# Top-k-masked SwiGLU projection gated by a routed mixture of experts

A Trainium2 kernel in Tile, and a series of changes to it. Each change is traced through the code, then its result is given.

`quick_path` normalises 1024 tokens in eight 128-row tiles, transposes them into `xnT`, and forms the gate rows `S[t]` and their magnitudes `A[t]`. For each group of four tiles a `Search` takes four counting steps towards a cut with about `AIM` = 691.5 of the 1376 magnitudes below it; `last` then counts exactly and takes the eight largest below the cut. Two shared experts and two gathered routed experts give the output gate, and `finish` transposes the masked rows, projects them down and stores `out`. Tagged pool slots and tracked reads and writes order the engines; all eight PSUM banks serve one tag, `mm`. `bad` collects every row or routing outcome the quick path cannot handle, and its total sets `flag`, under which `tc.If(v > 0)` runs the complete `general_path`.

## The inputs

The reference program's inputs, by name, type and shape:

~~~text
L0_attn_x: float32 [4, 256, 512]
L0_attn_w_gate: float32 [1376, 512]
L0_attn_w_up: float32 [1376, 512]
L0_attn_w_down: float32 [512, 1376]
L0_ffn_router_w: float32 [512, 16]
L0_ffn_router_b: float32 [16]
L0_ffn_router_bias: float32 [16]
L0_ffn_ew1: float32 [16, 512, 128]
L0_ffn_eb1: float32 [16, 128]
L0_ffn_ew2: float32 [16, 512, 128]
L0_ffn_eb2: float32 [16, 128]
L0_ffn_ew3: float32 [16, 128, 512]
L0_ffn_eb3: float32 [16, 512]
L0_ffn_sw1: float32 [512, 256]
L0_ffn_sb1: float32 [256]
L0_ffn_sw2: float32 [512, 256]
L0_ffn_sb2: float32 [256]
L0_ffn_sw3: float32 [256, 512]
L0_ffn_sb3: float32 [512]
~~~

## The kernel

This version passes the check below.

~~~python
from contextlib import ExitStack
import concourse.bass as bass
import concourse.tile as tile
from concourse import mybir
from concourse.bass import ts
from concourse.masks import make_identity
from concourse._compat import with_exitstack
F32 = mybir.dt.float32
F16 = mybir.dt.float16
BF16 = mybir.dt.bfloat16
I32 = mybir.dt.int32
AF = mybir.ActivationFunctionType
ALU = mybir.AluOpType
AX = mybir.AxisListType
PSUM = bass.MemoryType.PSUM
DRAM = bass.MemoryType.DRAM
P = 128
H = 512
HC = H // P
I = 1376
IC = (I + P - 1) // P
K_DROP = I // 2
N_TOK = 1024
HALF = 512
TPH = HALF // P
E = 16
NG = 4
EPG = E // NG
NCH = E + 2
EPS = 1e-5
NEG = -3.0e38
COLS = [(0, 512), (512, 512), (1024, I - 1024)]
AIM = K_DROP + 3.5
C0 = 0.78
DENS = 0.6135
NEAR = 3.6**2
GAINS = (1.0, 1.0, 0.5, 0.5)
ROW_BUFS = 5
SLOTS = 2
GW = I + E
@with_exitstack
def general_path(
    ctx: ExitStack,
    tc: tile.TileContext,
    x: bass.AP,
    wg: bass.AP,
    wu: bass.AP,
    wd: bass.AP,
    wexp: bass.AP,
    bcols: bass.AP,
    b3: bass.AP,
    rw: bass.AP,
    rb: bass.AP,
    rbias: bass.AP,
    out: bass.AP,
):
    nc = tc.nc
    const = ctx.enter_context(tc.tile_pool(name="const", bufs=1))
    big = ctx.enter_context(tc.tile_pool(name="big", bufs=1))
    rows = ctx.enter_context(tc.tile_pool(name="rows", bufs=1))
    work = ctx.enter_context(tc.tile_pool(name="work", bufs=2))
    small = ctx.enter_context(tc.tile_pool(name="small", bufs=2))
    route = ctx.enter_context(tc.tile_pool(name="route", bufs=1))
    dram = ctx.enter_context(tc.tile_pool(name="dram", bufs=2, space=DRAM))
    ps = ctx.enter_context(tc.tile_pool(name="ps", bufs=4, space=PSUM))
    ps_y = ctx.enter_context(tc.tile_pool(name="ps_y", bufs=4, space=PSUM))
    def psum(name):
        return ps.tile([P, 512], F32, tag="mm", name=name)
    NT = N_TOK // P
    x_sb = big.tile([P, NT, H], F32, tag="x", name="x_sb")
    for t in range(NT):
        nc.sync.dma_start(x_sb[:, t, :], x[ts(t, P), :])
    wg_sb = big.tile([P, HC, I], F32, tag="wg", name="wg_sb")
    for c in range(HC):
        nc.sync.dma_start(wg_sb[:, c, :], wg[ts(c, P), :])
    rw_sb = const.tile([P, HC, E], F32, tag="rw", name="rw_sb")
    nc.gpsimd.dma_start(rw_sb, rw)
    rb_sb = const.tile([P, E], F32, tag="rb", name="rb_sb")
    nc.gpsimd.dma_start(rb_sb, rb.partition_broadcast(P))
    rbias_sb = const.tile([P, E], F32, tag="rbias", name="rbias_sb")
    nc.gpsimd.dma_start(rbias_sb, rbias.partition_broadcast(P))
    bcols_sb = const.tile([P, 2 * NCH], F32, tag="bcols", name="bcols_sb")
    nc.gpsimd.dma_start(bcols_sb, bcols)
    b3_sb = const.tile([E + 1, H], F32, tag="b3", name="b3_sb")
    nc.gpsimd.dma_start(b3_sb, b3)
    wu_sb = big.tile([P, HC, I], F32, tag="wu", name="wu_sb")
    wd_sb = big.tile([P, IC, H], F32, tag="wd", name="wd_sb")
    def load_down_weights():
        for c in range(HC):
            nc.gpsimd.dma_start(wu_sb[:, c, :], wu[ts(c, P), :])
        full = I // P
        nc.gpsimd.dma_start(
            wd_sb[:, :full, :], wd[: full * P, :].rearrange("(c p) h -> p c h", p=P)
        )
        nc.gpsimd.dma_start(wd_sb[: I - full * P, full, :], wd[full * P :, :])
    ident = const.tile([P, P], F32, tag="ident", name="ident")
    make_identity(nc, ident)
    eps_sb = const.tile([P, 1], F32, tag="eps", name="eps_sb")
    nc.vector.memset(eps_sb, EPS)
    order = const.tile([P, E], F32, tag="order", name="order")
    nc.gpsimd.iota(
        order, [[-1, E]], base=E, channel_multiplier=0, allow_small_or_imprecise_dtypes=True
    )
    ones = const.tile([P, I], BF16, tag="ones", name="ones")
    nc.gpsimd.memset(ones, 1.0)
    xnT = big.tile([P, HC, N_TOK], F32, tag="xnT", name="xnT")
    mv = const.tile([P, NT, 2], F32, tag="mv", name="mv")
    rstd = const.tile([P, NT], F32, tag="rstd", name="rstd")
    def layernorm(half):
        t0 = half * TPH
        for t in range(t0, t0 + TPH):
            st = small.tile([P, 6], F32, tag="st", name=f"st{t}")
            nc.vector.bn_stats(st, x_sb[:, t, :])
            nc.vector.bn_aggr(mv[:, t, :], st)
        r = rstd[:, t0 : t0 + TPH]
        var = mv[:, t0 : t0 + TPH, 1]
        ve = small.tile([P, TPH], F32, tag="ve", name=f"ve{half}")
        nc.vector.tensor_single_scalar(ve, var, EPS, ALU.add)
        sd = small.tile([P, TPH], F32, tag="sd", name=f"sd{half}")
        nc.scalar.activation(sd, var, AF.Sqrt, bias=eps_sb)
        r0 = small.tile([P, TPH], F32, tag="r0", name=f"r0_{half}")
        nc.vector.reciprocal(r0, sd)
        q = small.tile([P, TPH], F32, tag="q", name=f"q{half}")
        nc.vector.tensor_mul(q, r0, r0)
        nc.vector.tensor_mul(q, q, ve)
        nc.vector.tensor_scalar(q, q, -0.5, 1.5, ALU.mult, ALU.add)
        nc.vector.tensor_mul(r, r0, q)
        for t in range(t0, t0 + TPH):
            xn = work.tile([P, H], F32, tag="h", name=f"xn{t}", bufs=3)
            nc.vector.tensor_scalar(
                xn, x_sb[:, t, :], mv[:, t, 0:1], rstd[:, t : t + 1], ALU.subtract, ALU.mult
            )
            pt = psum(f"pt{t}")
            for c in range(HC):
                nc.tensor.transpose(pt[:, ts(c, P)], xn[:, ts(c, P)], ident)
            nc.scalar.copy(xnT[:, :, ts(t, P)], pt.rearrange("p (c n) -> p c n", c=HC))
    def bc(ap, n):
        return ap.unsqueeze(2).to_broadcast([P, TPH, n])
    def top2(v, n, tag):
        w = order[:, E - n :].unsqueeze(1).to_broadcast([P, TPH, n])
        marks = []
        for step in range(2):
            m = route.tile([P, TPH], F32, tag="tm", name=f"tm{tag}{step}")
            nc.vector.tensor_reduce(m, v, AX.X, ALU.max)
            pr = route.tile([P, TPH, n], F32, tag=f"pr{n}", name=f"pr{tag}{step}")
            nc.vector.tensor_tensor(pr, v, bc(m, n), ALU.is_equal)
            nc.vector.tensor_tensor(pr, pr, w, ALU.mult)
            f = route.tile([P, TPH], F32, tag="tf", name=f"tf{tag}{step}")
            nc.vector.tensor_reduce(f, pr, AX.X, ALU.max)
            oh = route.tile([P, TPH, n], F32, tag=f"oh{n}_{step}", name=f"oh{tag}{step}")
            nc.vector.tensor_tensor(oh, pr, bc(f, n), ALU.is_equal)
            marks.append(oh)
            if step == 0:
                v2 = route.tile([P, TPH, n], F32, tag=f"v2{n}", name=f"v2{tag}")
                nc.vector.scalar_tensor_tensor(v2, oh, NEG, v, ALU.mult, ALU.add)
                v = v2
        both = route.tile([P, TPH, n], F32, tag=f"both{n}", name=f"both{tag}")
        nc.vector.tensor_add(both, marks[0], marks[1])
        return both
    def router(half):
        t0 = half * TPH
        pl = psum(f"pl{half}")
        lv = pl[:, : TPH * E].rearrange("p (t e) -> p t e", t=TPH)
        for j in range(TPH):
            for c in range(HC):
                nc.tensor.matmul(
                    lv[:, j, :],
                    xnT[:, c, ts(t0 + j, P)],
                    rw_sb[:, c, :],
                    start=(c == 0),
                    stop=(c == HC - 1),
                )
        lg = route.tile([P, TPH, E], F32, tag="lg", name=f"lg{half}")
        nc.vector.tensor_tensor(
            lg, lv, rb_sb.unsqueeze(1).to_broadcast([P, TPH, E]), ALU.add
        )
        mx = route.tile([P, TPH], F32, tag="mx", name=f"mx{half}")
        nc.vector.tensor_reduce(mx, lg, AX.X, ALU.max)
        nc.vector.tensor_tensor(lg, lg, bc(mx, E), ALU.subtract)
        sc = route.tile([P, TPH, E], F32, tag="sc", name=f"sc{half}")
        nc.scalar.activation(sc, lg, AF.Exp)
        sm = route.tile([P, TPH], F32, tag="sm", name=f"sm{half}")
        nc.vector.tensor_reduce(sm, sc, AX.X, ALU.add)
        nc.vector.reciprocal(sm, sm)
        nc.vector.tensor_tensor(sc, sc, bc(sm, E), ALU.mult)
        nc.vector.tensor_tensor(
            sc, sc, rbias_sb.unsqueeze(1).to_broadcast([P, TPH, E]), ALU.add
        )
        gm = route.tile([P, TPH, NG], F32, tag="gm", name=f"gm{half}")
        nc.vector.tensor_reduce(
            gm, sc.rearrange("p t (g e) -> p t g e", g=NG), AX.X, ALU.max
        )
        keep = top2(gm, NG, f"g{half}")
        nc.vector.tensor_scalar(keep, keep, -1.0, -NEG, ALU.add, ALU.mult)
        mk = route.tile([P, TPH, E], F32, tag="mk", name=f"mk{half}")
        nc.vector.tensor_tensor(
            mk.rearrange("p t (g e) -> p (t g) e", g=NG),
            sc.rearrange("p t (g e) -> p (t g) e", g=NG),
            keep.rearrange("p t g -> p (t g)").unsqueeze(2).to_broadcast([P, TPH * NG, EPG]),
            ALU.add,
        )
        gate = top2(mk, E, f"e{half}")
        nc.vector.tensor_mul(gate, gate, sc)
        pg = psum(f"pg{half}")
        for j in range(TPH):
            nc.tensor.transpose(pg[:E, ts(j, P)], gate[:, j, :], ident)
        gT = small.tile([E + 1, HALF], F32, tag="gT", name=f"gT{half}")
        nc.vector.memset(gT, 1.0)
        nc.vector.tensor_copy(gT[:E, :], pg[:E, :])
        gd = dram.tile([E, HALF], F32, tag="gd", name=f"gd{half}")
        nc.sync.dma_start(gd, gT[:E, :])
        return gT, gd
    def gate_proj(t):
        s = rows.tile([P, I], F32, tag="s", name=f"s{t}", bufs=5)
        a = rows.tile([P, I], F32, tag="a", name=f"a{t}", bufs=4)
        for lo, n in COLS:
            pz = psum(f"pz{t}_{lo}")
            for c in range(HC):
                nc.tensor.matmul(
                    pz[:, :n],
                    xnT[:, c, ts(t, P)],
                    wg_sb[:, c, lo : lo + n],
                    start=(c == 0),
                    stop=(c == HC - 1),
                )
            nc.scalar.activation(s[:, lo : lo + n], pz[:, :n], AF.Silu)
        nc.vector.tensor_single_scalar(
            a.bitcast(I32), s.bitcast(I32), 0x7FFFFFFF, ALU.bitwise_and
        )
        return s, a
    class Search:
        def __init__(self, tiles, on_act, name):
            self.tiles, self.on_act, self.name = tiles, on_act, name
            self.cand = small.tile([P, len(tiles)], I32, tag=f"cand{on_act}", name=f"cand{name}")
            nc.vector.memset(self.cand.bitcast(F32), 2.0)
            self.bit = 30
        def count(self, i, cnt, c):
            junk = work.tile([P, I], BF16, tag="junk_d", name=f"jd{self.name}_{i}", bufs=1)
            nc.vector.tensor_scalar(
                junk, self.tiles[i], c, None, ALU.is_lt, ALU.add, accum_out=cnt
            )
        def step(self):
            b = self.bit
            if b < 0:
                return
            self.bit -= 1
            n = len(self.tiles)
            cnt = small.tile([P, n], F32, tag=f"cnt{self.on_act}", name=f"cnt{self.name}_{b}")
            cf = self.cand.bitcast(F32)
            for i in range(n):
                if self.on_act:
                    junk = work.tile([P, I], BF16, tag="junk_a", name=f"ja{self.name}_{b}_{i}", bufs=1)
                    nc.scalar.activation(
                        junk,
                        self.tiles[i],
                        AF.Sign,
                        bias=cf[:, i : i + 1],
                        scale=-1.0,
                        accum_out=cnt[:, i : i + 1],
                    )
                else:
                    self.count(i, cnt[:, i : i + 1], cf[:, i : i + 1])
            most = float(2 * (K_DROP - 1) - I if self.on_act else K_DROP - 1)
            flip = small.tile([P, n], I32, tag=f"flip{self.on_act}", name=f"flip{self.name}_{b}")
            nc.vector.tensor_scalar(flip, cnt, most, float(2**b), ALU.is_gt, ALU.mult)
            if b:
                nc.vector.scalar_tensor_tensor(
                    self.cand, flip, 1 << (b - 1), self.cand, ALU.bitwise_or, ALU.bitwise_xor
                )
            else:
                nc.vector.tensor_tensor(self.cand, self.cand, flip, ALU.bitwise_xor)
        def finish(self):
            while self.bit >= 0:
                self.step()
            n = len(self.tiles)
            if self.on_act:
                one = small.tile([P, n], I32, tag="one", name=f"one{self.name}")
                nc.vector.memset(one, 1)
                nxt = small.tile([P, n], I32, tag="nxt", name=f"nxt{self.name}")
                nc.vector.tensor_tensor(nxt, self.cand, one, ALU.add)
                cnt = small.tile([P, n], F32, tag="cntx", name=f"cntx{self.name}")
                for i in range(n):
                    self.count(i, cnt[:, i : i + 1], nxt.bitcast(F32)[:, i : i + 1])
                up = small.tile([P, n], I32, tag="up", name=f"up{self.name}")
                nc.vector.tensor_single_scalar(up, cnt, float(K_DROP - 1), ALU.is_le)
                nc.vector.tensor_tensor(self.cand, self.cand, up, ALU.add)
            return self.cand.bitcast(F32)
    def drop_smallest(t, s, a, thr):
        junk = work.tile([P, I], BF16, tag="junk_d", name=f"jl{t}", bufs=1)
        below = small.tile([P, 1], F32, tag="below", name=f"below{t}")
        nc.vector.tensor_scalar(junk, a, thr, None, ALU.is_lt, ALU.add, accum_out=below)
        nc.vector.tensor_single_scalar(below, below, float(-K_DROP), ALU.add)
        eq = work.tile([P, I], F16, tag="eq", name=f"eq{t}", bufs=1)
        nc.vector.tensor_scalar(eq, a, thr, None, ALU.is_equal)
        run = work.tile([P, I], F16, tag="run", name=f"run{t}", bufs=1)
        nc.vector.tensor_tensor_scan(run, ones, eq, below, ALU.mult, ALU.add)
        nc.vector.scalar_tensor_tensor(eq, run, 0.0, eq, ALU.is_gt, ALU.mult)
        nc.vector.scalar_tensor_tensor(run, a, thr, eq, ALU.is_gt, ALU.max)
        nc.gpsimd.tensor_tensor(s, s, run, ALU.mult)
    def load_expert(half, e):
        w = work.tile([P, 3 * H], F32, tag="wexp", name=f"wexp{half}_{e}")
        nc.sync.dma_start(w, wexp[e])
        return w
    def moe(half, gT, gd, each):
        cols = slice(half * HALF, (half + 1) * HALF)
        y = []
        for j in range(TPH):
            py = ps_y.tile([P, H], F32, tag="y", name=f"py{half}_{j}")
            nc.tensor.matmul(py, gT[:, ts(j, P)], b3_sb, start=True, stop=False)
            y.append(py)
        def up(e):
            w = load_expert(half, e)
            gb = None
            if e < E:
                gb = work.tile([P, HALF], F32, tag="gb", name=f"gb{half}_{e}", bufs=3)
                nc.sync.dma_start(gb, gd[e].partition_broadcast(P))
            pa, pb = psum(f"pa{half}_{e}"), psum(f"pb{half}_{e}")
            for k, pk in enumerate((pa, pb)):
                for c in range(HC):
                    nc.tensor.matmul(
                        pk,
                        w[:, k * H + c * P : k * H + (c + 1) * P],
                        xnT[:, c, cols],
                        start=(c == 0),
                        stop=(c == HC - 1),
                    )
            h = work.tile([P, HALF], F32, tag="h", name=f"h{half}_{e}", bufs=3)
            nc.scalar.activation(h, pa, AF.Silu, bias=bcols_sb[:, e : e + 1])
            nc.vector.scalar_tensor_tensor(
                h, pb, bcols_sb[:, NCH + e : NCH + e + 1], h, ALU.add, ALU.mult
            )
            if gb is not None:
                nc.gpsimd.tensor_tensor(h, h, gb, ALU.mult)
            return w, h
        def down(e, w, h):
            for j in range(TPH):
                nc.tensor.matmul(
                    y[j], h[:, ts(j, P)], w[:, 2 * H :], start=False, stop=(e == NCH - 1)
                )
        prev = None
        for e in range(NCH):
            cur = up(e)
            each(e)
            if prev is not None:
                down(e - 1, *prev)
            prev = cur
        down(NCH - 1, *prev)
        g = []
        for j in range(TPH):
            gj = work.tile([P, H], F32, tag="g", name=f"g{half}_{j}", bufs=TPH)
            nc.scalar.activation(gj, y[j], AF.Silu)
            g.append(gj)
        return g
    def up_down(t, s, g):
        for lo, n in COLS:
            pu = psum(f"pu{t}_{lo}")
            for c in range(HC):
                nc.tensor.matmul(
                    pu[:, :n],
                    xnT[:, c, ts(t, P)],
                    wu_sb[:, c, lo : lo + n],
                    start=(c == 0),
                    stop=(c == HC - 1),
                )
            nc.vector.tensor_mul(s[:, lo : lo + n], s[:, lo : lo + n], pu[:, :n])
        sT = work.tile([P, IC, P], F32, tag="sT", name=f"sT{t}", bufs=1)
        for c0 in range(0, IC, 4):
            n = min(4, IC - c0)
            pt = psum(f"ps{t}_{c0}")
            for c in range(c0, c0 + n):
                w = min(P, I - c * P)
                nc.tensor.transpose(pt[:w, ts(c - c0, P)], s[:, c * P : c * P + w], ident)
            full = min(n, I // P - c0)
            nc.scalar.copy(
                sT[:, c0 : c0 + full, :],
                pt[:, : full * P].rearrange("p (c n) -> p c n", c=full),
            )
            if full < n:
                w = I - (c0 + full) * P
                nc.scalar.copy(sT[:w, c0 + full, :], pt[:w, ts(full, P)])
        po = psum(f"po{t}")
        for c in range(IC):
            w = min(P, I - c * P)
            nc.tensor.matmul(
                po, sT[:w, c, :], wd_sb[:w, c, :], start=(c == 0), stop=(c == IC - 1)
            )
        nc.vector.tensor_mul(g, po, g)
        nc.gpsimd.tensor_tensor(g, g, x_sb[:, t, :], ALU.add)
        nc.sync.dma_start(out[ts(t, P), :], g)
    for half in range(2):
        layernorm(half)
    load_down_weights()
    routed = [router(half) for half in range(2)]
    S, A = {}, {}
    def half_moe(half):
        t0 = half * TPH
        searches = [
            Search([A[t0], A[t0 + 1]], False, f"d{half}"),
            Search([A[t0 + 2], A[t0 + 3]], True, f"a{half}"),
        ]
        def each(e):
            if e < E:
                for _ in range(2):
                    for q in searches:
                        q.step()
            elif e == E:
                for i, q in enumerate(searches):
                    thr = q.finish()
                    for k in range(2):
                        t = t0 + 2 * i + k
                        drop_smallest(t, S[t], A[t], thr[:, k : k + 1])
        return moe(half, *routed[half], each)
    for t in range(TPH):
        S[t], A[t] = gate_proj(t)
    g0 = half_moe(0)
    for j in range(TPH):
        up_down(j, S[j], g0[j])
        S[TPH + j], A[TPH + j] = gate_proj(TPH + j)
    g1 = half_moe(1)
    for j in range(TPH):
        up_down(TPH + j, S[TPH + j], g1[j])
@with_exitstack
def quick_path(
    ctx: ExitStack,
    tc: tile.TileContext,
    x: bass.AP,
    wg: bass.AP,
    wu: bass.AP,
    wd: bass.AP,
    wexp: bass.AP,
    bcols: bass.AP,
    b3: bass.AP,
    rw: bass.AP,
    rb: bass.AP,
    rbias: bass.AP,
    out: bass.AP,
    flag: bass.AP,
):
    nc = tc.nc
    NT = N_TOK // P
    const = ctx.enter_context(tc.tile_pool(name="const", bufs=1))
    big = ctx.enter_context(tc.tile_pool(name="big", bufs=1))
    rows = ctx.enter_context(tc.tile_pool(name="rows", bufs=1))
    work = ctx.enter_context(tc.tile_pool(name="work", bufs=2))
    small = ctx.enter_context(tc.tile_pool(name="small", bufs=2))
    route = ctx.enter_context(tc.tile_pool(name="route", bufs=1))
    dram = ctx.enter_context(tc.tile_pool(name="dram", bufs=1, space=DRAM))
    ps = ctx.enter_context(tc.tile_pool(name="ps", bufs=8, space=PSUM))
    def psum(name):
        return ps.tile([P, 512], F32, tag="mm", name=name)
    def load_x(t, again=""):
        xt = work.tile([P, H], F32, tag="x", name=f"x{again}{t}", bufs=4)
        nc.sync.dma_start(xt, x[ts(t, P), :])
        return xt
    wg_sb = big.tile([P, IC * H], F32, tag="wgd", name="wg_sb")[:, : HC * GW].rearrange(
        "p (c n) -> p c n", c=HC
    )
    wg_v = wg.rearrange("(c p) n -> p c n", p=P)
    def load_wg(k):
        lo, n = COLS[k]
        nc.sync.dma_start(wg_sb[:, :, lo : lo + n], wg_v[:, :, lo : lo + n])
    X = {0: load_x(0)}
    load_wg(0)
    for t in range(1, 4):
        X[t] = load_x(t)
    load_wg(1)
    nc.sync.dma_start(wg_sb[:, :, I:], rw)
    load_wg(2)
    rb_sb = const.tile([P, E], F32, tag="rb", name="rb_sb")
    nc.gpsimd.dma_start(rb_sb, rb.partition_broadcast(P))
    rbias_sb = const.tile([P, E], F32, tag="rbias", name="rbias_sb")
    nc.gpsimd.dma_start(rbias_sb, rbias.partition_broadcast(P))
    bcols_sb = const.tile([P, 2 * NCH], F32, tag="bcols", name="bcols_sb")
    nc.gpsimd.dma_start(bcols_sb, bcols)
    b3_sb = const.tile([E + 1, H], F32, tag="b3", name="b3_sb")
    nc.gpsimd.dma_start(b3_sb, b3)
    ident = const.tile([P, P], F32, tag="ident", name="ident")
    make_identity(nc, ident)
    eps_sb = const.tile([P, 1], F32, tag="eps", name="eps_sb")
    nc.vector.memset(eps_sb, EPS)
    ones = const.tile([P, P], F32, tag="ones", name="ones")
    nc.gpsimd.memset(ones, 1.0)
    def iota(n, step, base, mult, name):
        v = const.tile([P, n], F32, tag=name, name=name)
        nc.gpsimd.iota(
            v, [[step, n]], base=base, channel_multiplier=mult, allow_small_or_imprecise_dtypes=True
        )
        return v
    order = iota(E, -1, E, 0, "order")
    iota8 = iota(8, 1, K_DROP, 0, "iota8")
    rowid = iota(3, 1, 3 * P * E, 3, "rowid")
    expid = iota(1, 0, E, 0, "expid")
    xnT = big.tile([P, HC, N_TOK], F32, tag="xnT", name="xnT")
    mv = const.tile([P, NT, 2], F32, tag="mv", name="mv")
    rstd = const.tile([P, NT], F32, tag="rstd", name="rstd")
    def layernorm(t0, n):
        for t in range(t0, t0 + n):
            st = small.tile([P, 6], F32, tag="st", name=f"st{t}")
            nc.vector.bn_stats(st, X[t])
            nc.vector.bn_aggr(mv[:, t, :], st)
        r = rstd[:, t0 : t0 + n]
        var = mv[:, t0 : t0 + n, 1]
        ve = small.tile([P, n], F32, tag="ve", name=f"ve{t0}")
        nc.vector.tensor_single_scalar(ve, var, EPS, ALU.add)
        sd = small.tile([P, n], F32, tag="sd", name=f"sd{t0}")
        nc.scalar.activation(sd, var, AF.Sqrt, bias=eps_sb)
        r0 = small.tile([P, n], F32, tag="r0", name=f"r0_{t0}")
        nc.vector.reciprocal(r0, sd)
        q = small.tile([P, n], F32, tag="q", name=f"q{t0}")
        nc.vector.tensor_mul(q, r0, r0)
        nc.vector.tensor_mul(q, q, ve)
        nc.vector.tensor_scalar(q, q, -0.5, 1.5, ALU.mult, ALU.add)
        nc.vector.tensor_mul(r, r0, q)
        for t in range(t0, t0 + n):
            xn = work.tile([P, H], F32, tag="xn", name=f"xn{t}")
            nc.vector.tensor_scalar(
                xn, X[t], mv[:, t, 0:1], rstd[:, t : t + 1], ALU.subtract, ALU.mult
            )
            pt = psum(f"pt{t}")
            for c in range(HC):
                nc.tensor.transpose(pt[:, ts(c, P)], xn[:, ts(c, P)], ident)
            nc.scalar.copy(xnT[:, :, ts(t, P)], pt.rearrange("p (c n) -> p c n", c=HC))
    lg = route.tile([P, NT, E], F32, tag="lg", name="lg")
    asum = const.tile([P, NT], F32, tag="asum", name="asum")
    S, A = {}, {}
    def gate(t, k):
        lo, n = COLS[k]
        w = n + E if k == 2 else n
        if k == 0:
            S[t] = rows.tile([P, I], F32, tag=f"s{t}", name=f"s{t}")
        pz = psum(f"pz{t}_{lo}")
        for c in range(HC):
            nc.tensor.matmul(
                pz[:, :w],
                xnT[:, c, ts(t, P)],
                wg_sb[:, c, lo : lo + w],
                start=(c == 0),
                stop=(c == HC - 1),
            )
        nc.scalar.activation(S[t][:, lo : lo + n], pz[:, :n], AF.Silu)
        if k == 2:
            nc.vector.tensor_tensor(lg[:, t, :], pz[:, n : n + E], rb_sb, ALU.add)
    def absolute(t):
        A[t] = row(f"a{t}")[:, :I]
        nc.scalar.activation(A[t], S[t], AF.Abs, accum_out=asum[:, t : t + 1])
    def row(name):
        return rows.tile([P, IC * P], F32, tag="row", name=name, bufs=ROW_BUFS)
    bad = const.tile([P, NT + 1], F32, tag="bad", name="bad")
    class Search:
        def __init__(self, t0, n, on_dve):
            self.t0, self.n, self.on_dve = t0, n, on_dve
            self.c = small.tile([P, n], F32, tag="c", name=f"c{t0}")
            mean = asum[:, t0 : t0 + n]
            nc.vector.tensor_single_scalar(self.c, mean, C0 / I, ALU.mult)
            self.slope = small.tile([P, n], F32, tag="slope", name=f"slope{t0}")
            nc.vector.tensor_single_scalar(self.slope, mean, -1.0 / (DENS * I * I), ALU.mult)
        def step(self, k):
            t0, n = self.t0, self.n
            d = small.tile([P, n], F32, tag="d", name=f"d{t0}_{k}")
            for i in range(n):
                c, cnt = self.c[:, i : i + 1], d[:, i : i + 1]
                if i < self.on_dve:
                    junk = work.tile([P, I], BF16, tag="junk_d", name=f"jd{t0}_{k}_{i}", bufs=1)
                    nc.vector.tensor_scalar(
                        junk, A[t0 + i], c, None, ALU.is_lt, ALU.add, accum_out=cnt
                    )
                else:
                    junk = work.tile([P, I], BF16, tag="junk_a", name=f"ja{t0}_{k}_{i}", bufs=1)
                    nc.scalar.activation(
                        junk, A[t0 + i], AF.Sign, bias=c, scale=-1.0, accum_out=cnt
                    )
            if self.on_dve:
                dd = d[:, : self.on_dve]
                nc.vector.tensor_single_scalar(dd, dd, -AIM, ALU.add)
            da = d[:, self.on_dve :]
            nc.vector.tensor_scalar(da, da, 0.5, I / 2 - AIM, ALU.mult, ALU.add)
            m = small.tile([P, n], F32, tag="m", name=f"m{t0}_{k}")
            nc.vector.tensor_mul(m, d, d)
            nc.vector.scalar_tensor_tensor(m, m, NEAR, self.slope, ALU.is_gt, ALU.mult)
            nc.vector.scalar_tensor_tensor(d, d, GAINS[k], m, ALU.mult, ALU.mult)
            nc.vector.tensor_add(self.c, self.c, d)
        def last(self, i0, i1):
            t0, n = self.t0, self.n
            if i0 == 0:
                self.cnt = small.tile([P, n], F32, tag="cnt", name=f"cnt{t0}")
                self.v = small.tile([P, n, 8], F32, tag="v", name=f"v{t0}")
            for i in range(i0, i1):
                w = rows.tile([P, I], F32, tag="w", name=f"w{t0 + i}")
                nc.vector.tensor_scalar(
                    w, A[t0 + i], self.c[:, i : i + 1], None, ALU.is_lt, ALU.add,
                    accum_out=self.cnt[:, i : i + 1],
                )
                nc.vector.scalar_tensor_tensor(
                    w, A[t0 + i], self.c[:, i : i + 1], A[t0 + i], ALU.is_lt, ALU.mult
                )
                nc.vector.max(self.v[:, i, :], w)
        def thresholds(self):
            t0, n = self.t0, self.n
            def b8(ap):
                return ap.unsqueeze(2).to_broadcast([P, n, 8])
            hit = small.tile([P, n, 8], F32, tag="hit", name=f"hit{t0}")
            nc.vector.tensor_tensor(
                hit, iota8.unsqueeze(1).to_broadcast([P, n, 8]), b8(self.cnt), ALU.is_equal
            )
            nc.vector.tensor_mul(hit, hit, self.v)
            self.thr = small.tile([P, n], F32, tag="thr", name=f"thr{t0}")
            nc.vector.tensor_reduce(self.thr, hit, AX.X, ALU.add)
            nc.vector.tensor_tensor(hit, self.v, b8(self.thr), ALU.is_gt)
            over = small.tile([P, n], F32, tag="over", name=f"over{t0}")
            nc.vector.tensor_reduce(over, hit, AX.X, ALU.add)
            nc.vector.scalar_tensor_tensor(
                over, over, float(K_DROP), self.cnt, ALU.add, ALU.is_equal
            )
            nc.vector.scalar_tensor_tensor(over, self.thr, 0.0, over, ALU.is_gt, ALU.mult)
            nc.vector.tensor_scalar(bad[:, t0 : t0 + n], over, -1.0, 1.0, ALU.mult, ALU.add)
        def mask(self, i):
            t = self.t0 + i
            nc.vector.scalar_tensor_tensor(
                S[t], A[t], self.thr[:, i : i + 1], S[t], ALU.is_gt, ALU.mult
            )
    def expert_tiles(name):
        w12 = work.tile([P, 2 * H], F32, tag="w12", name=f"w12{name}")
        w3 = work.tile([P, H], F32, tag="w3", name=f"w3{name}", bufs=4)
        return w12, w3
    def bc(ap, n):
        return ap.unsqueeze(2).to_broadcast([P, NT, n])
    def top2(v, n, tag):
        w = order[:, E - n :].unsqueeze(1).to_broadcast([P, NT, n])
        marks = []
        for step in range(2):
            m = route.tile([P, NT], F32, tag="tm", name=f"tm{tag}{step}")
            nc.vector.tensor_reduce(m, v, AX.X, ALU.max)
            pr = route.tile([P, NT, n], F32, tag=f"pr{n}", name=f"pr{tag}{step}")
            nc.vector.tensor_tensor(pr, v, bc(m, n), ALU.is_equal)
            nc.vector.tensor_tensor(pr, pr, w, ALU.mult)
            f = route.tile([P, NT], F32, tag="tf", name=f"tf{tag}{step}")
            nc.vector.tensor_reduce(f, pr, AX.X, ALU.max)
            oh = route.tile([P, NT, n], F32, tag=f"oh{n}_{step}", name=f"oh{tag}{step}")
            nc.vector.tensor_tensor(oh, pr, bc(f, n), ALU.is_equal)
            marks.append(oh)
            if step == 0:
                v2 = route.tile([P, NT, n], F32, tag=f"v2{n}", name=f"v2{tag}")
                nc.vector.scalar_tensor_tensor(v2, oh, NEG, v, ALU.mult, ALU.add)
                v = v2
        both = route.tile([P, NT, n], F32, tag=f"both{n}", name=f"both{tag}")
        nc.vector.tensor_add(both, marks[0], marks[1])
        return both
    def scores():
        mx = route.tile([P, NT], F32, tag="mx", name="mx")
        nc.vector.tensor_reduce(mx, lg, AX.X, ALU.max)
        nc.vector.tensor_tensor(lg, lg, bc(mx, E), ALU.subtract)
        sc = route.tile([P, NT, E], F32, tag="sc", name="sc")
        nc.scalar.activation(sc, lg, AF.Exp)
        sm = route.tile([P, NT], F32, tag="sm", name="sm")
        nc.vector.tensor_reduce(sm, sc, AX.X, ALU.add)
        nc.vector.reciprocal(sm, sm)
        nc.vector.tensor_tensor(sc, sc, bc(sm, E), ALU.mult)
        nc.vector.tensor_tensor(
            sc, sc, rbias_sb.unsqueeze(1).to_broadcast([P, NT, E]), ALU.add
        )
        return sc
    def choose():
        sc = scores()
        gm = route.tile([P, NT, NG], F32, tag="gm", name="gm")
        nc.vector.tensor_reduce(
            gm, sc.rearrange("p t (g e) -> p t g e", g=NG), AX.X, ALU.max
        )
        keep = top2(gm, NG, "g")
        nc.vector.tensor_scalar(keep, keep, -1.0, -NEG, ALU.add, ALU.mult)
        mk = route.tile([P, NT, E], F32, tag="mk", name="mk")
        nc.vector.tensor_tensor(
            mk.rearrange("p t (g e) -> p (t g) e", g=NG),
            sc.rearrange("p t (g e) -> p (t g) e", g=NG),
            keep.rearrange("p t g -> p (t g)").unsqueeze(2).to_broadcast([P, NT * NG, EPG]),
            ALU.add,
        )
        return sc, top2(mk, E, "e")
    def fetch(sc, both):
        pc = psum("pc")
        nc.tensor.matmul(
            pc[:, : NT * E], ones, both.rearrange("p t e -> p (t e)"), start=True, stop=True
        )
        use = route.tile([P, E], F32, tag="use", name="use")
        nc.vector.tensor_reduce(
            use, pc[:, : NT * E].rearrange("p (t e) -> p e t", t=NT), AX.X, ALU.add
        )
        nc.vector.scalar_tensor_tensor(use, use, 0.0, order, ALU.is_gt, ALU.mult)
        first = route.tile([P, 8], F32, tag="first", name="first")
        nc.vector.max(first, use)
        nc.vector.tensor_single_scalar(
            bad[:, NT : NT + 1], first[:, SLOTS : SLOTS + 1], 0.0, ALU.is_gt
        )
        back = route.tile([P, SLOTS], F32, tag="back", name="back")
        nc.vector.tensor_single_scalar(back, first[:, :SLOTS], -3.0 * P, ALU.mult)
        wrow = route.tile([P, SLOTS, 3], I32, tag="wrow", name="wrow")
        for j in range(SLOTS):
            nc.vector.tensor_scalar(wrow[:, j, :], rowid, back[:, j : j + 1], None, ALU.add)
        grow = route.tile([P, SLOTS], I32, tag="grow", name="grow")
        nc.vector.tensor_scalar(
            grow, first[:, :SLOTS], -1.0, expid[:, 0:1], ALU.mult, ALU.add
        )
        gates = both
        nc.vector.tensor_mul(gates, both, sc)
        gT = route.tile([E + 1, N_TOK], F32, tag="gT", name="gT")
        nc.vector.memset(gT, 1.0)
        for half in range(2):
            pg = psum(f"pg{half}")
            for j in range(4):
                nc.tensor.transpose(pg[:E, ts(j, P)], gates[:, 4 * half + j, :], ident)
            nc.vector.tensor_copy(gT[:E, ts(half, 512)], pg[:E, :])
        gd = dram.tile([E, N_TOK], F32, tag="gd", name="gd")
        nc.sync.dma_start(gd, gT[:E, :])
        slots = []
        for j in range(SLOTS):
            w = expert_tiles(f"slot{j}")
            for k, part in enumerate((w[0][:, :H], w[0][:, H:], w[1])):
                nc.gpsimd.indirect_dma_start(
                    out=part,
                    out_offset=None,
                    in_=wexp.rearrange("e p (k h) -> (e p k) h", k=3),
                    in_offset=bass.IndirectOffsetOnAxis(ap=wrow[:, j, k : k + 1], axis=0),
                )
            gb = rows.tile([P, N_TOK], F32, tag=f"gb{j}", name=f"gb{j}")
            nc.gpsimd.indirect_dma_start(
                out=gb,
                out_offset=None,
                in_=gd,
                in_offset=bass.IndirectOffsetOnAxis(ap=grow[:, j : j + 1], axis=0),
            )
            mark = route.tile([P, E], F32, tag="mark", name=f"mark{j}")
            nc.vector.tensor_scalar(mark, use, first[:, j : j + 1], None, ALU.is_equal)
            b = route.tile([P, 2], F32, tag=f"bs{j}", name=f"bs{j}")
            for k in range(2):
                tmp = route.tile([P, E], F32, tag="btmp", name=f"btmp{j}{k}")
                nc.vector.scalar_tensor_tensor(
                    tmp, bcols_sb[:, k * NCH : k * NCH + E], 1.0, mark, ALU.mult, ALU.mult,
                    accum_out=b[:, k : k + 1],
                )
            slots.append((w, b[:, 0:1], b[:, 1:2], gb))
        return gT, slots
    def up(t):
        for lo, n in COLS:
            pu = psum(f"pu{t}_{lo}")
            for c in range(HC):
                nc.tensor.matmul(
                    pu[:, :n],
                    xnT[:, c, ts(t, P)],
                    wu_sb[:, c, lo : lo + n],
                    start=(c == 0),
                    stop=(c == HC - 1),
                )
            nc.vector.tensor_mul(S[t][:, lo : lo + n], S[t][:, lo : lo + n], pu[:, :n])
    def expert(name, w, b1, b2, gb):
        h = rows.tile([P, N_TOK], F32, tag=f"h{name}", name=f"h{name}")
        for half in range(2):
            cols = ts(half, 512)
            pa, pb = psum(f"pa{name}_{half}"), psum(f"pb{name}_{half}")
            for k, pk in enumerate((pa, pb)):
                for c in range(HC):
                    nc.tensor.matmul(
                        pk,
                        w[0][:, k * H + c * P : k * H + (c + 1) * P],
                        xnT[:, c, cols],
                        start=(c == 0),
                        stop=(c == HC - 1),
                    )
            nc.scalar.activation(h[:, cols], pa, AF.Silu, bias=b1)
            nc.vector.scalar_tensor_tensor(h[:, cols], pb, b2, h[:, cols], ALU.add, ALU.mult)
            if gb is not None:
                nc.gpsimd.tensor_tensor(h[:, cols], h[:, cols], gb[:, cols], ALU.mult)
        return w[1], h
    def finish(t, gT, ex):
        xt = load_x(t, "r")
        py = psum(f"py{t}")
        nc.tensor.matmul(py, gT[:, ts(t, P)], b3_sb, start=True, stop=False)
        for i, (w, h) in enumerate(ex):
            nc.tensor.matmul(
                py, h[:, ts(t, P)], w, start=False, stop=(i == len(ex) - 1)
            )
        g = work.tile([P, H], F32, tag="xn", name=f"g{t}")
        nc.scalar.activation(g, py, AF.Silu)
        s = S[t]
        sT = row(f"sT{t}").rearrange("p (c n) -> p c n", c=IC)
        for c0 in range(0, IC, 4):
            n = min(4, IC - c0)
            pt = psum(f"ps{t}_{c0}")
            for c in range(c0, c0 + n):
                w = min(P, I - c * P)
                nc.tensor.transpose(pt[:w, ts(c - c0, P)], s[:, c * P : c * P + w], ident)
            full = min(n, I // P - c0)
            nc.scalar.copy(
                sT[:, c0 : c0 + full, :],
                pt[:, : full * P].rearrange("p (c n) -> p c n", c=full),
            )
            if full < n:
                w = I - (c0 + full) * P
                nc.scalar.copy(sT[:w, c0 + full, :], pt[:w, ts(full, P)])
        po = psum(f"po{t}")
        for c in range(IC):
            w = min(P, I - c * P)
            nc.tensor.matmul(
                po, sT[:w, c, :], wd_sb[:w, c, :], start=(c == 0), stop=(c == IC - 1)
            )
        nc.vector.tensor_mul(g, po, g)
        nc.gpsimd.tensor_tensor(g, g, xt, ALU.add)
        nc.sync.dma_start(out[ts(t, P), :], g)
    layernorm(0, 2)
    layernorm(2, 2)
    for t in range(4, NT):
        X[t] = load_x(t)
    shared = []
    for e in range(E, NCH):
        w = expert_tiles(f"shared{e}")
        nc.sync.dma_start(w[0], wexp[e, :, : 2 * H])
        nc.sync.dma_start(w[1], wexp[e, :, 2 * H :])
        shared.append((w, bcols_sb[:, e : e + 1], bcols_sb[:, NCH + e : NCH + e + 1], None))
    wu_sb = big.tile([P, HC, I], F32, tag="wu", name="wu_sb")
    wu_v = wu.rearrange("(c p) n -> p c n", p=P)
    for lo, n in COLS:
        nc.sync.dma_start(wu_sb[:, :, lo : lo + n], wu_v[:, :, lo : lo + n])
    for k in range(3):
        for t in range(4):
            gate(t, k)
    layernorm(4, 4)
    for t in range(4):
        absolute(t)
    qa = Search(0, 4, 2)
    for t in range(4, NT):
        for k in range(3):
            gate(t, k)
        qa.step(t - 4)
    wd_sb = big.tile([P, IC * H], F32, tag="wgd", name="wd_sb").rearrange(
        "p (c n) -> p c n", c=IC
    )
    full = I // P
    nc.sync.dma_start(
        wd_sb[:, :full, :], wd[: full * P, :].rearrange("(c p) h -> p c h", p=P)
    )
    nc.sync.dma_start(wd_sb[: I - full * P, full, :], wd[full * P :, :])
    chosen = choose()
    ex = [expert("s0", *shared[0])]
    gT, routed = fetch(*chosen)
    qa.last(0, 4)
    qa.thresholds()
    ex.append(expert("s1", *shared[1]))
    for t in range(4):
        qa.mask(t)
        absolute(4 + t)
        up(t)
    qb = Search(4, 4, 0)
    for t in range(4, NT):
        qb.step(t - 4)
        up(t)
    ex.append(expert("r0", *routed[0]))
    qb.last(0, 2)
    ex.append(expert("r1", *routed[1]))
    qb.last(2, 4)
    qb.thresholds()
    for t in range(NT):
        if t < 4:
            qb.mask(t)
        finish(t, gT, ex)
    worst = small.tile([P, 1], F32, tag="worst", name="worst")
    nc.vector.tensor_reduce(worst, bad, AX.X, ALU.add)
    pf = psum("pf")
    nc.tensor.matmul(pf[:1, :1], worst, ones[:, 0:1], start=True, stop=True)
    nc.vector.tensor_single_scalar(flag[:1, :], pf[:1, :1], 0.0, ALU.is_gt)
def swiglu_topk_gated_by_moe_kernel(
    tc: tile.TileContext,
    x: bass.AP,
    wg: bass.AP,
    wu: bass.AP,
    wd: bass.AP,
    wexp: bass.AP,
    bcols: bass.AP,
    b3: bass.AP,
    rw: bass.AP,
    rb: bass.AP,
    rbias: bass.AP,
    out: bass.AP,
):
    nc = tc.nc
    args = (x, wg, wu, wd, wexp, bcols, b3, rw, rb, rbias, out)
    with ExitStack() as keep:
        pool = keep.enter_context(tc.tile_pool(name="flag", bufs=1))
        flag = pool.tile([P, 1], I32, tag="flag", name="flag")
        quick_path(tc, *args, flag)
        v = nc.values_load(flag[0:1, 0:1], min_val=0, max_val=1)
        with tc.If(v > 0):
            general_path(tc, *args)
def _layout(inputs):
    import numpy as np
    a = {k: np.asarray(v) for k, v in inputs.items()}
    def experts(routed, shared):
        sh = shared.reshape(H, 2, P).transpose(1, 0, 2)
        w = np.concatenate([routed, sh], 0)
        return w.reshape(NCH, HC, P, P).transpose(0, 2, 1, 3).reshape(NCH, P, H)
    w3 = np.concatenate([a["L0_ffn_ew3"], a["L0_ffn_sw3"].reshape(2, P, H)], 0)
    wexp = np.concatenate(
        [
            experts(a["L0_ffn_ew1"], a["L0_ffn_sw1"]),
            experts(a["L0_ffn_ew2"], a["L0_ffn_sw2"]),
            w3,
        ],
        2,
    )
    bcols = np.concatenate(
        [
            a["L0_ffn_eb1"],
            a["L0_ffn_sb1"].reshape(2, P),
            a["L0_ffn_eb2"],
            a["L0_ffn_sb2"].reshape(2, P),
        ],
        0,
    ).T
    arrays = {
        "x": a["L0_attn_x"].reshape(N_TOK, H),
        "wg": a["L0_attn_w_gate"].T,
        "wu": a["L0_attn_w_up"].T,
        "wd": a["L0_attn_w_down"].T,
        "wexp": wexp,
        "bcols": bcols,
        "b3": np.concatenate([a["L0_ffn_eb3"], a["L0_ffn_sb3"][None]], 0),
        "rw": a["L0_ffn_router_w"].reshape(HC, P, E).transpose(1, 0, 2),
        "rb": a["L0_ffn_router_b"],
        "rbias": a["L0_ffn_router_bias"],
    }
    return {k: np.ascontiguousarray(v) for k, v in arrays.items()}
def kernel(**inputs):
    import concourse.bacc as _bacc
    import concourse.tile as _tile
    from concourse import mybir as _mybir
    from concourse.bass_utils import run_bass_kernel_spmd as _run
    nc = _bacc.Bacc("TRN2", target_bir_lowering=False, num_devices=1)
    arrays, args = {}, []
    for name, a in _layout(inputs).items():
        arrays[f"in_{name}_dram"] = a
        args.append(
            nc.dram_tensor(f"in_{name}_dram", a.shape, _mybir.dt.from_np(a.dtype), kind="ExternalInput").ap()
        )
    args.append(nc.dram_tensor("out_0_dram", (N_TOK, H), F32, kind="ExternalOutput").ap())
    with _tile.TileContext(nc) as tc:
        swiglu_topk_gated_by_moe_kernel(tc, *args)
    r = _run(nc, [arrays], core_ids=[0])
    return r.results[0]["out_0_dram"].reshape(inputs["L0_attn_x"].shape)
~~~

## The check

Each version is built for the chip and then run in the instruction-level simulator with its race detector on. The run must end, and the outputs must be finite and agree with the reference within bounds. A version can fail by a data race (a PSUM bank conflict among them), a semaphore race, a deadlock, NaN or inf, wrong values, a read of memory that it has not written, or a refusal by the build. The simulator fills memory that was never written with NaN and refuses most reads of bytes that still belong to an earlier tile. Tile gives a tile its slot at its first write; tiles of one tag take their slots in the order in which the code first writes them, while other ready work may be reordered; a deadlock over slots is found when the kernel is built.

## Change 1, to the kernel above

~~~diff
--- before.py
+++ after.py
@@ -34,6 +34,7 @@
 C0 = 0.78
 DENS = 0.6135
 NEAR = 3.6**2
+ON_DVE = 2
 GAINS = (1.0, 1.0, 0.5, 0.5)
 ROW_BUFS = 5
 SLOTS = 2
@@ -547,8 +548,8 @@
         return rows.tile([P, IC * P], F32, tag="row", name=name, bufs=ROW_BUFS)
     bad = const.tile([P, NT + 1], F32, tag="bad", name="bad")
     class Search:
-        def __init__(self, t0, n, on_dve):
-            self.t0, self.n, self.on_dve = t0, n, on_dve
+        def __init__(self, t0, n):
+            self.t0, self.n = t0, n
             self.c = small.tile([P, n], F32, tag="c", name=f"c{t0}")
             mean = asum[:, t0 : t0 + n]
             nc.vector.tensor_single_scalar(self.c, mean, C0 / I, ALU.mult)
@@ -559,7 +560,7 @@
             d = small.tile([P, n], F32, tag="d", name=f"d{t0}_{k}")
             for i in range(n):
                 c, cnt = self.c[:, i : i + 1], d[:, i : i + 1]
-                if i < self.on_dve:
+                if i < ON_DVE:
                     junk = work.tile([P, I], BF16, tag="junk_d", name=f"jd{t0}_{k}_{i}", bufs=1)
                     nc.vector.tensor_scalar(
                         junk, A[t0 + i], c, None, ALU.is_lt, ALU.add, accum_out=cnt
@@ -569,11 +570,10 @@
                     nc.scalar.activation(
                         junk, A[t0 + i], AF.Sign, bias=c, scale=-1.0, accum_out=cnt
                     )
-            if self.on_dve:
-                dd = d[:, : self.on_dve]
-                nc.vector.tensor_single_scalar(dd, dd, -AIM, ALU.add)
-            da = d[:, self.on_dve :]
-            nc.vector.tensor_scalar(da, da, 0.5, I / 2 - AIM, ALU.mult, ALU.add)
+            nc.vector.tensor_single_scalar(d[:, :ON_DVE], d[:, :ON_DVE], -AIM, ALU.add)
+            nc.vector.tensor_scalar(
+                d[:, ON_DVE:], d[:, ON_DVE:], 0.5, I / 2 - AIM, ALU.mult, ALU.add
+            )
             m = small.tile([P, n], F32, tag="m", name=f"m{t0}_{k}")
             nc.vector.tensor_mul(m, d, d)
             nc.vector.scalar_tensor_tensor(m, m, NEAR, self.slope, ALU.is_gt, ALU.mult)
@@ -659,7 +659,7 @@
             sc, sc, rbias_sb.unsqueeze(1).to_broadcast([P, NT, E]), ALU.add
         )
         return sc
-    def choose():
+    def router():
         sc = scores()
         gm = route.tile([P, NT, NG], F32, tag="gm", name="gm")
         nc.vector.tensor_reduce(
@@ -674,8 +674,7 @@
             keep.rearrange("p t g -> p (t g)").unsqueeze(2).to_broadcast([P, NT * NG, EPG]),
             ALU.add,
         )
-        return sc, top2(mk, E, "e")
-    def fetch(sc, both):
+        both = top2(mk, E, "e")
         pc = psum("pc")
         nc.tensor.matmul(
             pc[:, : NT * E], ones, both.rearrange("p t e -> p (t e)"), start=True, stop=True
@@ -824,7 +823,7 @@
     layernorm(4, 4)
     for t in range(4):
         absolute(t)
-    qa = Search(0, 4, 2)
+    qa = Search(0, 4)
     for t in range(4, NT):
         for k in range(3):
             gate(t, k)
@@ -837,24 +836,22 @@
         wd_sb[:, :full, :], wd[: full * P, :].rearrange("(c p) h -> p c h", p=P)
     )
     nc.sync.dma_start(wd_sb[: I - full * P, full, :], wd[full * P :, :])
-    chosen = choose()
     ex = [expert("s0", *shared[0])]
-    gT, routed = fetch(*chosen)
     qa.last(0, 4)
+    ex.append(expert("s1", *shared[1]))
     qa.thresholds()
-    ex.append(expert("s1", *shared[1]))
+    gT, routed = router()
     for t in range(4):
         qa.mask(t)
         absolute(4 + t)
         up(t)
-    qb = Search(4, 4, 0)
+    qb = Search(4, 4)
     for t in range(4, NT):
         qb.step(t - 4)
         up(t)
     ex.append(expert("r0", *routed[0]))
-    qb.last(0, 2)
+    qb.last(0, 4)
     ex.append(expert("r1", *routed[1]))
-    qb.last(2, 4)
     qb.thresholds()
     for t in range(NT):
         if t < 4:
~~~

This change gives both quick-path searches the same two-column VectorE, two-column ScalarE counting split, merges `choose` and `fetch` into `router` called after `qa.thresholds()`, and calls `qb.last(0, 4)` once. Two things are to be checked: whether every column of `d` holds its count minus `AIM` in both searches, and whether the `w12` slots that `router` refills are released by `expert("s0")` and `expert("s1")`.

Both searches have n = 4, so `d` has four columns. For i = 0 and 1 the VectorE `tensor_scalar` with `ALU.is_lt` puts the count below `c` into column i, and `d[:, :ON_DVE]` then has `-AIM` added. For i = 2 and 3 ScalarE sums the signs of c - a over 1376 elements, which is 2·count - 1376. Times 0.5, plus 688 - 691.5, that is count - 691.5. The two slices cover columns 0-1 and 2-3 once each, so every column holds its count minus `AIM`. A tie counts one half and only steers `c`, since `last` counts anew.

Tag `w12` has two slots, taken by the tiles of `shared16` and `shared17`. Their only readers are the `pa` and `pb` matmuls, 16 in each of `expert("s0", ...)` and `expert("s1", ...)`, and both calls stand before `router()`. Those matmuls need `xnT` and PSUM banks, and with `gb` None neither expert reads a gather. Both slots are released without anything from `router`. Tag `w3` has four slots for four tiles.

Verdict: it passes the check.

Result: the version passed the check.

## Change 2, to the kernel above

~~~diff
--- before.py
+++ after.py
@@ -558,22 +558,12 @@
             t0, n = self.t0, self.n
             d = small.tile([P, n], F32, tag="d", name=f"d{t0}_{k}")
             for i in range(n):
-                c, cnt = self.c[:, i : i + 1], d[:, i : i + 1]
-                if i < self.on_dve:
-                    junk = work.tile([P, I], BF16, tag="junk_d", name=f"jd{t0}_{k}_{i}", bufs=1)
-                    nc.vector.tensor_scalar(
-                        junk, A[t0 + i], c, None, ALU.is_lt, ALU.add, accum_out=cnt
-                    )
-                else:
-                    junk = work.tile([P, I], BF16, tag="junk_a", name=f"ja{t0}_{k}_{i}", bufs=1)
-                    nc.scalar.activation(
-                        junk, A[t0 + i], AF.Sign, bias=c, scale=-1.0, accum_out=cnt
-                    )
-            if self.on_dve:
-                dd = d[:, : self.on_dve]
-                nc.vector.tensor_single_scalar(dd, dd, -AIM, ALU.add)
-            da = d[:, self.on_dve :]
-            nc.vector.tensor_scalar(da, da, 0.5, I / 2 - AIM, ALU.mult, ALU.add)
+                junk = work.tile([P, I], BF16, tag="junk_a", name=f"ja{t0}_{k}_{i}", bufs=1)
+                nc.scalar.activation(
+                    junk, A[t0 + i], AF.Sign, bias=self.c[:, i : i + 1], scale=-1.0,
+                    accum_out=d[:, i : i + 1],
+                )
+            nc.vector.tensor_scalar(d, d, 0.5, I / 2 - AIM, ALU.mult, ALU.add)
             m = small.tile([P, n], F32, tag="m", name=f"m{t0}_{k}")
             nc.vector.tensor_mul(m, d, d)
             nc.vector.scalar_tensor_tensor(m, m, NEAR, self.slope, ALU.is_gt, ALU.mult)
~~~

In the quick path's `Search.step`, this change counts every tile with a ScalarE `AF.Sign` activation and rescales all of `d` with one `tensor_scalar`, dropping the VectorE counting branch. Two things are to be checked: whether `0.5 * d + I / 2 - AIM` turns each Sign sum into the count below `c` minus `AIM`, and whether the activations write every column of `d` before that rescale reads it.

Each activation has `scale=-1.0` and `bias=self.c[:, i : i + 1]`. The Trainium skill's page "ScalarE: Activation LUTs" gives an activation as the function of scale times input plus bias, so it evaluates the sign of c - a. With B of the 1376 magnitudes below `c` and none equal, the sum is B - (1376 - B) = 2B - 1376. Half of that plus `I / 2 - AIM`, which is 688 - 691.5, gives B - 691.5, the count minus `AIM`. A magnitude equal to `c` counts one half; this only moves the estimate, because `last` counts again with `ALU.is_lt`.

Both `Search` objects have n = 4, and the loop passes `accum_out=d[:, i : i + 1]` for i = 0 to 3, so the four accumulations cover all of `d`. The following `tensor_scalar` reads the whole tile and therefore depends on all four. The `junk_a` tile has one slot and no reader; ScalarE alone writes it, in turn, so the slot comes free as each activation ends. No column is read unwritten.

Verdict: it passes the check.

Result: the version passed the check.

## Change 3, on top of change 2

~~~diff
--- before.py
+++ after.py
@@ -34,6 +34,7 @@
 C0 = 0.78
 DENS = 0.6135
 NEAR = 3.6**2
+ON_DVE = 2
 GAINS = (1.0, 1.0, 0.5, 0.5)
 ROW_BUFS = 5
 SLOTS = 2
@@ -547,8 +548,8 @@
         return rows.tile([P, IC * P], F32, tag="row", name=name, bufs=ROW_BUFS)
     bad = const.tile([P, NT + 1], F32, tag="bad", name="bad")
     class Search:
-        def __init__(self, t0, n, on_dve):
-            self.t0, self.n, self.on_dve = t0, n, on_dve
+        def __init__(self, t0, n):
+            self.t0, self.n = t0, n
             self.c = small.tile([P, n], F32, tag="c", name=f"c{t0}")
             mean = asum[:, t0 : t0 + n]
             nc.vector.tensor_single_scalar(self.c, mean, C0 / I, ALU.mult)
@@ -649,7 +650,7 @@
             sc, sc, rbias_sb.unsqueeze(1).to_broadcast([P, NT, E]), ALU.add
         )
         return sc
-    def choose():
+    def router():
         sc = scores()
         gm = route.tile([P, NT, NG], F32, tag="gm", name="gm")
         nc.vector.tensor_reduce(
@@ -664,8 +665,7 @@
             keep.rearrange("p t g -> p (t g)").unsqueeze(2).to_broadcast([P, NT * NG, EPG]),
             ALU.add,
         )
-        return sc, top2(mk, E, "e")
-    def fetch(sc, both):
+        both = top2(mk, E, "e")
         pc = psum("pc")
         nc.tensor.matmul(
             pc[:, : NT * E], ones, both.rearrange("p t e -> p (t e)"), start=True, stop=True
@@ -814,7 +814,7 @@
     layernorm(4, 4)
     for t in range(4):
         absolute(t)
-    qa = Search(0, 4, 2)
+    qa = Search(0, 4)
     for t in range(4, NT):
         for k in range(3):
             gate(t, k)
@@ -827,24 +827,22 @@
         wd_sb[:, :full, :], wd[: full * P, :].rearrange("(c p) h -> p c h", p=P)
     )
     nc.sync.dma_start(wd_sb[: I - full * P, full, :], wd[full * P :, :])
-    chosen = choose()
     ex = [expert("s0", *shared[0])]
-    gT, routed = fetch(*chosen)
     qa.last(0, 4)
+    ex.append(expert("s1", *shared[1]))
     qa.thresholds()
-    ex.append(expert("s1", *shared[1]))
+    gT, routed = router()
     for t in range(4):
         qa.mask(t)
         absolute(4 + t)
         up(t)
-    qb = Search(4, 4, 0)
+    qb = Search(4, 4)
     for t in range(4, NT):
         qb.step(t - 4)
         up(t)
     ex.append(expert("r0", *routed[0]))
-    qb.last(0, 2)
+    qb.last(0, 4)
     ex.append(expert("r1", *routed[1]))
-    qb.last(2, 4)
     qb.thresholds()
     for t in range(NT):
         if t < 4:
~~~

This change drops the quick-path `Search` argument `on_dve`, merges `choose` and `fetch` into `router`, calls it after `qa.thresholds()`, and issues `qb.last(0, 4)` as one call. Two things are to be checked: whether the `w12` and `w3` slots that `router` needs for its gathers come free without waiting on later work that needs them, and whether no remaining code in quick-path `Search` reads `self.on_dve`.

`router` calls `expert_tiles` for `slot0` and `slot1`. Tag `w12` has two slots, held by `shared16` and `shared17`, whose readers are the `pa` and `pb` matmuls of `expert("s0", ...)` and `expert("s1", ...)`. Both calls now stand before `gT, routed = router()`. They read `xnT` and the loaded weights, and their `gb` is None, so no gather feeds them. Once their 16 matmuls each are done, both `w12` slots are free for the gathers. Tag `w3` has `bufs=4`: two shared and two routed tiles fill it, and none of the four has to be released first. The readers of the gathered tiles, `expert("r0", ...)`, `expert("r1", ...)` and `finish`, hold nothing that the gathers wait for.

`step` in the version it starts from counts with `AF.Sign` for every i and rescales `d` whole, with no branch on the split. `last`, `thresholds` and `mask` use `self.t0`, `self.n`, `self.c`, `self.cnt`, `self.v` and `self.thr`. Both constructions, `Search(0, 4)` and `Search(4, 4)`, match the two remaining arguments, so no read of `self.on_dve` is left.

Verdict: it passes the check.

Result: the version passed the check.

## Change 4, on top of change 1

~~~diff
--- before.py
+++ after.py
@@ -450,7 +450,7 @@
     def psum(name):
         return ps.tile([P, 512], F32, tag="mm", name=name)
     def load_x(t, again=""):
-        xt = work.tile([P, H], F32, tag="x", name=f"x{again}{t}", bufs=4)
+        xt = work.tile([P, H], F32, tag="x", name=f"x{again}{t}", bufs=3)
         nc.sync.dma_start(xt, x[ts(t, P), :])
         return xt
     wg_sb = big.tile([P, IC * H], F32, tag="wgd", name="wg_sb")[:, : HC * GW].rearrange(
~~~

This change lowers the slot count of tag `x` in the quick path's `load_x` from four to three. Two things are to be checked: whether three slots hold all the `x` tiles that `layernorm(4, 4)` keeps live between its statistics pass and its normalising pass, and whether the load of `X[3]` can obtain its slot without depending on weight loads issued after it on `nc.sync`.

`layernorm(4, 4)` first runs `nc.vector.bn_stats(st, X[t])` for t = 4 to 7. It then computes `rstd` columns 4 to 7 together from `var = mv[:, t0 : t0 + n, 1]`, ending in `nc.vector.tensor_mul(r, r0, q)`. Only afterwards does the `tensor_scalar` into `xn` read `X[4]` for the last time. Four `x` tiles are live at once, against three slots.

The load of `X[3]` needs the slot of `X[0]`, last read in `layernorm(0, 2)`. That read needs `X[0]`, `X[1]`, `eps_sb` and small arithmetic, and nothing from `load_wg(1)` or later loads. This place holds.

After `layernorm(0, 2)` and `layernorm(2, 2)` release `X[1]` to `X[3]`, the tiles `X[4]`, `X[5]` and `X[6]` fill the three slots. `X[7]` waits for one of them; the first release is the normalising read of `X[4]`; that waits for `rstd`, which waits for the statistics of `X[7]`. The circle closes. `gate` for tiles 4 to 7 then lacks `xnT`, so `wg_sb` keeps the single `wgd` slot and `wd_sb` never gets it.

Verdict: it deadlocks.

Result: the version deadlocked.

~~~text
DeadlockException: Deadlock detected!
Tile x7_198 (needed by I-199, InstDMACopy from kernel.py::454) is waiting for a slot of tag 'x' of pool 'work' (bufs=3); all of that tag's slots are held by x4_192, x5_194, x6_196.
Tile wd_sb_503 (needed by I-504, InstDMACopy from kernel.py::835) is waiting for a slot of tag 'wgd' of pool 'big' (bufs=1); all of that tag's slots are held by wg_sb_82.
If the tiles on a line above must be live at the same time, raise bufs= for their tag or give some of them another tag.
  line 939, in kernel: with _tile.TileContext(nc) as tc:
~~~

## Change 5, to the kernel above

~~~diff
--- before.py
+++ after.py
@@ -449,7 +449,7 @@
     def psum(name):
         return ps.tile([P, 512], F32, tag="mm", name=name)
     def load_x(t, again=""):
-        xt = work.tile([P, H], F32, tag="x", name=f"x{again}{t}", bufs=4)
+        xt = work.tile([P, H], F32, tag="x", name=f"x{again}{t}", bufs=3)
         nc.sync.dma_start(xt, x[ts(t, P), :])
         return xt
     wg_sb = big.tile([P, IC * H], F32, tag="wgd", name="wg_sb")[:, : HC * GW].rearrange(
~~~

This change gives the `x` tiles that the quick path's `load_x` allocates three slots instead of four, leaving the order of loads and layernorm calls as it was. Two things are to be checked: whether the early load of `X[3]` gets a slot from work that needs nothing queued behind it, and whether `X[7]` can get a slot before `layernorm(4, 4)` last reads `X[4]`.

With three slots, `X[0]`, `X[1]` and `X[2]` take them all, and `X[3]` needs the slot of `X[0]`. The last reader of `X[0]` is the `tensor_scalar` into `xn` in `layernorm(0, 2)`. It needs the statistics of `X[0]` and `X[1]`, whose loads stand before that of `X[3]`, together with `eps_sb` and a free slot of tag `xn`, which has two. No weight load behind `X[3]` enters that chain, so `X[3]` gets its slot.

`X[4]`, `X[5]` and `X[6]` then take the slots that `X[1]`, `X[2]` and `X[3]` leave after `layernorm(2, 2)`: three of three. In `layernorm(4, 4)` the loop over `bn_stats` and `bn_aggr` covers t = 4 to 7 before any normalising, and `var` spans columns 4 to 7 of `mv`.

So the load of `X[7]` waits for `X[4]` to be released, that release waits for a read using `rstd[:, 4:5]`, `rstd` waits for column 7 of `mv`, and column 7 waits for the load of `X[7]`. Nothing in the circle can start. Behind it `gate(7, 2)` cannot read `wg_sb`, so `wd_sb` waits forever for the one `wgd` slot.

Verdict: it deadlocks.

Result: the version deadlocked.

~~~text
DeadlockException: Deadlock detected!
Tile x7_198 (needed by I-199, InstDMACopy from kernel.py::453) is waiting for a slot of tag 'x' of pool 'work' (bufs=3); all of that tag's slots are held by x4_192, x5_194, x6_196.
Tile wd_sb_503 (needed by I-504, InstDMACopy from kernel.py::836) is waiting for a slot of tag 'wgd' of pool 'big' (bufs=1); all of that tag's slots are held by wg_sb_82.
If the tiles on a line above must be live at the same time, raise bufs= for their tag or give some of them another tag.
  line 942, in kernel: with _tile.TileContext(nc) as tc:
~~~
